# A change to a kernel

A Trainium2 kernel in raw Bass. Each change is traced through the code before it is run; then its result is given, and at the end why.

## The inputs

The reference program's inputs, by name, type and shape:

~~~text
x: float32 [4, 512, 256]
ctx_768: float32 [4, 64, 192]
L0_attn_Wq: float32 [256, 256]
L0_attn_Wk: float32 [256, 256]
L0_attn_Wv: float32 [256, 256]
L0_attn_Wo: float32 [256, 256]
L0_xattn_Wq: float32 [256, 1024]
L0_xattn_Wk: float32 [192, 1024]
L0_xattn_Wv: float32 [192, 1024]
L0_xattn_Wo: float32 [1024, 256]
L0_xattn_bo: float32 [256]
L0_ffn_router_w: float32 [8, 256]
L0_ffn_router_b: float32 [8]
L0_ffn_experts_inter: float32 [7, 256, 1024]
L0_ffn_experts_out: float32 [7, 1024, 256]
L1_attn_Wq: float32 [256, 256]
L1_attn_bq: float32 [256]
L1_attn_Wk: float32 [256, 256]
L1_attn_bk: float32 [256]
L1_attn_Wv: float32 [256, 256]
L1_attn_bv: float32 [256]
L1_attn_Wo: float32 [256, 256]
L1_attn_bo: float32 [256]
L1_xattn_Wq: float32 [256, 256]
L1_xattn_bq: float32 [256]
L1_xattn_Wkv: float32 [512, 192]
L1_xattn_bkv: float32 [512]
L1_xattn_Wo: float32 [256, 256]
L1_xattn_bo: float32 [256]
L1_ffn_wg: float32 [256, 8]
L1_ffn_w1: float32 [8, 256, 1024]
L1_ffn_b1: float32 [8, 1024]
L1_ffn_w2: float32 [8, 1024, 256]
L1_ffn_b2: float32 [8, 256]
L2_attn_W_in: float32 [1024, 256]
L2_attn_conv_w: float32 [512, 1, 4]
L2_attn_conv_b: float32 [512]
L2_attn_W_x: float32 [33, 512]
L2_attn_W_dt: float32 [512, 1]
L2_attn_b_dt: float32 [512]
L2_attn_A_log: float32 [16]
L2_attn_D_param: float32 [512]
L2_attn_W_out: float32 [256, 512]
L2_attn_ln_g: float32 [512]
L2_attn_ln_b: float32 [512]
L2_xattn_g_x: float32 [256]
L2_xattn_b_x: float32 [256]
L2_xattn_g_c: float32 [192]
L2_xattn_b_c: float32 [192]
L2_xattn_Wq: float32 [256, 1024]
L2_xattn_Wk: float32 [192, 1024]
L2_xattn_Wv: float32 [192, 1024]
L2_xattn_Wo: float32 [1024, 256]
L2_ffn_w_gate: float32 [768, 256]
L2_ffn_w_up: float32 [768, 256]
L2_ffn_w_down: float32 [256, 768]
L3_attn_A: float32 [64, 64]
L3_attn_B: float32 [64, 256]
L3_attn_C: float32 [256, 64]
L3_attn_gamma: float32 [256]
L3_attn_beta: float32 [256]
L3_xattn_Wq: float32 [256, 256]
L3_xattn_bq: float32 [256]
L3_xattn_Wk: float32 [192, 256]
L3_xattn_bk: float32 [256]
L3_xattn_Wv: float32 [192, 256]
L3_xattn_bv: float32 [256]
L3_xattn_Wo: float32 [256, 256]
L3_xattn_bo: float32 [256]
L3_ffn_w_gate: float32 [256, 8]
L3_ffn_w_expert: float32 [256, 256]
L3_ffn_b_expert: float32 [256]
~~~

## The kernel

This version passes the check below. Parts that the changes do not touch are left out, as marked.

~~~python
from contextlib import ExitStack
import concourse.bass as bass
from concourse import mybir
F32 = mybir.dt.float32
BF16 = mybir.dt.bfloat16
I32 = mybir.dt.int32
U32 = mybir.dt.uint32
ACT = mybir.ActivationFunctionType
ALU = mybir.AluOpType
AX = mybir.AxisListType.X
P = 128
BATCH, SEQ, DM = 4, 512, 256
TOK = BATCH * SEQ
TILES = TOK // P
QT = SEQ // P
KC = DM // P
HEADS = 16
BANK = 512
# ... lines 19 to 36 left out
    def sb(self, name, shape, dt=F32):
        return self.stack.enter_context(self.nc.sbuf_tensor(f"{self.prefix}_{name}", list(shape), dt))
    def ps(self, name, shape, dt=F32):
        return self.stack.enter_context(self.nc.psum_tensor(f"{self.prefix}_{name}", list(shape), dt))
    def sem(self, name):
        self.sems.append(self.nc.alloc_semaphore(f"{self.prefix}_{name}"))
        return self.sems[-1]
    def block(self):
        return self.nc.Block()
class Chain:
    def __init__(self, eng, sem, base=0):
        self.eng, self.sem, self.base, self.n = eng, sem, base, 0
    def step(self, ins):
        self.n += 1
        ins.then_inc(self.sem, 1)
        self.eng.wait_ge(self.sem, self.base + self.n)
def setup_constants(nc, S, c):
    c["ident"] = S.sb("ident", [P, P])
# ... lines 55 to 58 left out
        def _(pool):
            nc.gpsimd.memset(c["ident"][:], 0.0).then_inc(made, 1)
            nc.gpsimd.memset(c["ones"][:], 1.0).then_inc(made, 1)
            pool.wait_ge(made, 2)
            nc.gpsimd.affine_select(out=c["ident"][:], in_=c["ident"][:], compare_op=ALU.not_equal, fill=1.0,
                                    base=0, pattern=[[-1, P]], channel_multiplier=1).then_inc(made, 1)
            pool.wait_ge(made, 3)
def row_stats_to_affine(nc, ch, st, mean, rstd, tmp, half):
    ch.step(nc.vector.tensor_tensor(mean, st[:, :, 1], st[:, :, 4], ALU.add))
    ch.step(nc.vector.tensor_scalar(mean, mean, 0.5, None, ALU.mult))
    ch.step(nc.vector.tensor_tensor(tmp, st[:, :, 1], mean, ALU.subtract))
    ch.step(nc.vector.tensor_tensor(tmp, tmp, tmp, ALU.mult))
    ch.step(nc.vector.tensor_tensor(rstd, st[:, :, 2], st[:, :, 5], ALU.add))
    ch.step(nc.vector.tensor_scalar(rstd, rstd, 1.0 / (2 * half), LN_EPS, ALU.mult, ALU.add))
    ch.step(nc.vector.tensor_tensor(rstd, rstd, tmp, ALU.add))
# ... lines 74 to 76 left out
    def _(sp):
        for dst, src in loads[0::2]:
            sp.dma_start(dst, src).then_inc(loaded[0], 16)
        if loads:
            sp.wait_ge(loaded[0], 16 * len(loads[0::2]))
# ... lines 82 to 120 left out
            def _(pe):
                turn_blocks(nc, pe, groups, pt, c["ident"], loads, loaded, tr_ready, copied)
            @block.scalar
            def _(act):
                from_act(act)
                copy_blocks(act, nc.scalar.copy, groups, pt, tr_ready, copied[0], 0, 2)
                if loads[1::2]:
                    act.wait_ge(loaded[1], 16 * len(loads[1::2]))
            @block.vector
            def _(dve):
                copy_blocks(dve, nc.vector.tensor_copy, groups, pt, tr_ready, copied[1], 1, 2)
def normalise(nc, c, name, affine, loads, groups):
    x, xn, xnT, ident = c["x"], c["xn"], c["xnT"], c["ident"]
    rounds = 1 if affine is None else 2
    with Scope(nc, name) as S:
        st = S.sb("stats", [P, TILES, 6])
        mean, rstd, tmp = (S.sb(n, [P, TILES]) for n in ("mean", "rstd", "tmp"))
# ... lines 138 to 141 left out
        var_ready, std_ready, step = S.sem("var_ready"), S.sem("std_ready"), S.sem("step")
# ... lines 143 to 200 left out
HD = DM // HEADS
# ... lines 202 to 219 left out
def self_attention(nc, name, c, wts, given, window):
    x, xn, xnT = c["x"], c["xn"], c["xnT"]
# ... lines 222 to 230 left out
    WU = NU // QT
# ... lines 232 to 234 left out
    AT_NM, AT_TURN, AT_BACK, AT_Y, AT_LOAD = (1, 4, 6, 7, (3, 5)) if window else (3, 7, 11, 14, (8, 12))
    with Scope(nc, name) as S:
# ... lines 237 to 262 left out
        part = [S.sb(n, [P, 2 * KC, SEQ], BF16) for n in ("hi", "mid", "lo")]
# ... lines 264 to 278 left out
        A, B = Bank(S, "bank_a"), Bank(S, "bank_b")
# ... lines 280 to 295 left out
        with S.block() as block:
            @block.tensor
            def _(pe):
                def project(b, j):
                    bank, at = (A, 0) if j < KC else (B, 1)
                    qk_at[b, j] = bank, at, bank.take(pe)
                    for kc in range(KC):
                        ins = nc.tensor.matmul(m_ps[:, at, :], wqk[:, kc, j // KC, j % KC * P:(j % KC + 1) * P],
                                               xnT[:, kc, b * SEQ:(b + 1) * SEQ], start=kc == 0, stop=kc == KC - 1)
                    ins.then_inc(bank.ready, 1)
# ... lines 306 to 352 left out
                def weigh(n):
# ... lines 354 to 362 left out
                    q0, cols = (kt * P, prob_units[kt * WU][2]) if window else (0, SEQ)
# ... lines 364 to 373 left out
                        ins = nc.tensor.transpose(m_ps[:, 1, q * P:(q + 1) * P], o_raw[:, s % 2, q * P:(q + 1) * P], c["ident"][:])
# ... lines 375 to 380 left out
                            ins = nc.tensor.transpose(m_ps[:, at, q * P:(q + 1) * P], o_n[:, b % 2, q, k * P:(k + 1) * P], c["ident"][:])
# ... lines 382 to 410 left out
                for s in range(NG):
                    b, g = s // GROUPS, s % GROUPS
                    for i in range(NU):
# ... lines 414 to 427 left out
                        if i in AT_LOAD and b < 2:
                            half = AT_LOAD.index(i)
# ... lines 430 to 493 left out
                V.tensor_copy(identb[:], c["ident"][:]).then_inc(cleared, 1)
# ... lines 495 to 529 left out
            def _(act):
                E = nc.scalar
                def evacuate(b, j):
# ... lines 533 to 540 left out
                    scale = HD ** -0.5 if j < KC else 1.0
                    bias = bqk[:, j:j + 1] if given else 0.0
# ... lines 543 to 557 left out
                def copy_out(s):
                    act.wait_ge(pv_done, (s + 1) * QT)
                    if s >= 2:
                        act.wait_ge(B.ready, turn_at[s - 2])
                    E.copy(o_raw[:, s % 2, :], o_ps[:]).then_inc(o_copied, 1)
# ... lines 563 to 586 left out
            def _(pool):
                G = nc.gpsimd
# ... lines 589 to 687 left out
CT = CTOK // P
CK = ((0, P), (P, CD - P))
HK = HEADS * CTX
def cross_attention(nc, name, c, wts, dh, out_in=False, norm_ctx=False, clamp=None):
    x, xnT, ident, ones = c["x"], c["xnT"], c["ident"], c["ones"]
# ... lines 693 to 697 left out
    with Scope(nc, name) as S:
# ... lines 699 to 704 left out
        flag = S.sb("flag", [P, 1], I32) if guarded else None
        with Scope(nc, name + "p") as W:
# ... lines 707 to 727 left out
            with Scope(nc, name + "r") as R:
# ... lines 729 to 774 left out
                if norm_ctx:
                    st, mean, rstd, tmp = R.sb("st", [P, CT, 6]), R.sb("mean", [P, CT]), R.sb("rstd", [P, CT]), R.sb("tmp", [P, CT])
                    step, var_ready, std_ready = R.sem("step"), R.sem("var_ready"), R.sem("std_ready")
# ... lines 778 to 793 left out
                        def _(act):
                            act.wait_ge(var_ready, 1)
                            nc.scalar.activation(tmp[:], tmp[:], ACT.Sqrt).then_inc(std_ready, 1)
            if norm_ctx:
                prepare(nc, name + "c", c, [], turn_ctx)
            with Scope(nc, name + "k") as R:
                kv_ps = R.ps("kv_ps", [P, 4, BANK])
                kv_ready, kv_free = R.sem("kv_ready"), R.sem("kv_free")
                with R.block() as block:
# ... lines 803 to 812 left out
                    def _(dve):
                        for j in range(2 * NC):
                            n, cc = j // NC, j % NC
                            dve.wait_ge(kv_ready, j + 1)
                            scale = dh ** -0.5 if n == 0 else 1.0
# ... lines 818 to 844 left out
                    def _(pool):
                        for b in range(BATCH):
                            if b >= 2:
                                pool.wait_ge(vo_ready, b - 1)
                            diagonal(nc.gpsimd, b, 1).then_inc(v_diag_ready, 1)
# ... lines 850 to 908 left out
                            ch.step(v.tensor_reduce(sums[:, 2 * BATCH:], c["xn"][:].rearrange("p t n -> p (t n)"), AX, ALU.add))
# ... lines 910 to 930 left out
        t_ps = S.ps("t_ps", [P, HK])
# ... lines 932 to 954 left out
        def run(eng, program, if_nan=False):
# ... lines 956 to 961 left out
        with S.block() as block:
# ... lines 963 to 978 left out
            def _(pe):
                def program():
                    pe.sem_inc(pT_ready, 2)
                    def scores(b, q, t):
                        pe.wait_ge(x_staged, t + 1)
                        pe.wait_ge(shifted_ready, t + 1)
                        for half in range(2):
                            cols = bass.ts(half, BANK)
# ... lines 987 to 1088 left out
NE = 8
BIG = 1 << 20
def route(nc, S, name, c, gate_w, gate_b, transposed, choices, capacity, dropped_expert=None):
    xnT, ident, ones = c["xnT"], c["ident"], c["ones"]
    T3 = [P, TILES, NE]
    res = {n: [S.sb(f"{n}{j}", [P, TILES]) for j in range(choices)] for n in ("weight", "keep", "slot")}
    with Scope(nc, name) as R:
# ... lines 1096 to 1103 left out
        bias = None
        if gate_b is not None:
            bias = R.sb("bias", [P, NE])
# ... lines 1107 to 1116 left out
        before = R.sb("before", [P, P])
        lg_ready, shifted_ready, exp_ready, mask_ready, counts_ready, step, made = (R.sem(n) for n in (
            "lg_ready", "shifted_ready", "exp_ready", "mask_ready", "counts_ready", "step", "made"))
# ... lines 1120 to 1125 left out
            def _(pool):
                nc.gpsimd.iota(number[:], pattern=[[1, NE]], base=0, channel_multiplier=0,
                               allow_small_or_imprecise_dtypes=True).then_inc(made, 1)
                nc.gpsimd.memset(before[:], 1.0).then_inc(made, 1)
                pool.wait_ge(made, 2)
                nc.gpsimd.affine_select(out=before[:], in_=before[:], compare_op=ALU.is_ge, fill=0.0, base=-1,
                                        pattern=[[1, P]], channel_multiplier=-1).then_inc(made, 1)
# ... lines 1133 to 1145 left out
            def _(act):
                act.wait_ge(shifted_ready, 1)
                nc.scalar.activation(probs[:], logits[:], ACT.Exp).then_inc(exp_ready, 1)
# ... lines 1149 to 1219 left out
def gated_linear(nc, name, c, wts, capacity):
    x, xnT = c["x"], c["xnT"]
    with Scope(nc, name) as S:
# ... lines 1223 to 1227 left out
        scale, biased = S.sb("scale", [P, TILES]), S.sb("biased", [P, 2, DM])
        y_ready, y_read, step = S.sem("y_ready"), S.sem("y_read"), S.sem("step")
        with S.block() as block:
            @block.tensor
            def _(pe):
                for t in range(TILES):
                    if t >= 4:
                        pe.wait_ge(y_read, t - 3)
                    for k in range(KC):
                        ins = nc.tensor.matmul(y_ps[:, t % 4, 0:DM], xnT[:, k, t * P:(t + 1) * P], w[:, k, :], start=k == 0, stop=k == KC - 1)
                    ins.then_inc(y_ready, 1)
# ... lines 1239 to 1250 left out
def mixture(nc, name, c, wts, n_exp, choices, disp, eout, filled):
    x, xn, ident, ones = c["x"], c["xn"], c["ident"], c["ones"]
# ... lines 1253 to 1260 left out
    with Scope(nc, name) as S:
# ... lines 1262 to 1270 left out
        b1_sb = None if l0 else S.sb("b1", [P, NE, HC])
# ... lines 1272 to 1290 left out
        t_ps = S.ps("t_ps", [P, KC, cap])
# ... lines 1292 to 1305 left out
        with S.block() as block:
# ... lines 1307 to 1431 left out
            def _(act):
                def body(e, u, turn):
                    for m in range(0, HC, 2):
                        act.wait_ge(h_ready, e * HC + (m + 1))
                        bias = 0.0 if l0 else b1_sb[:, bass.ds(e, 1), m]
# ... lines 1437 to 1442 left out
def quantised_ffn(nc, name, c, wts):
    x, xn, xnT, ident, ones = c["x"], c["xn"], c["xnT"], c["ident"], c["ones"]
    FF = 768
    FC = FF // P
    QB = 32
    with Scope(nc, name) as S:
# ... lines 1449 to 1459 left out
            step = R.sem("step")
# ... lines 1461 to 1482 left out
        up, gate = S.sb("up", [P, FC, TOK]), S.sb("gate", [P, FC, TOK])
        scratch = xn[:].rearrange("p t n -> p (t n)").rearrange("p (u n) -> p u n", u=2)
        QN = 5
# ... lines 1486 to 1488 left out
        scale = S.sb("scale", [P, QN, 2])
# ... lines 1490 to 1493 left out
         y_ready, y_added) = (S.sem(n) for n in ("step", "peak_ready", "row_ps_ready", "row_ready", "all_ready", "x_quantised", "ff_ready",
                                                 "ff_copied", "rounded", "sig_ready", "o_ready", "y_ready", "y_added"))
# ... lines 1496 to 1613 left out
def state_space(nc, name, c, wts):
    x, xn, xnT, ident = c["x"], c["xn"], c["xnT"], c["ident"]
    NS = 64
    ROUNDS = 9
    with Scope(nc, name) as S:
# ... lines 1619 to 1626 left out
                def _(dve):
                    nc.vector.memset(bT[:], 0.0)
                    nc.vector.memset(pw[:], 0.0)
# ... lines 1630 to 1641 left out
        with S.block() as block:
# ... lines 1643 to 1670 left out
            def _(dve):
                dve.wait_ge(u_ready, 1)
                nc.vector.tensor_copy(X[:], u_ps[:]).then_inc(added, 1)
                for r in range(ROUNDS):
                    s = 1 << r
                    dve.wait_ge(u_ready, r + 2)
                    nc.vector.tensor_tensor(X[:, :, s:], X[:, :, s:], u_ps[:, :, 0:SEQ - s], ALU.add).then_inc(added, 1)
            @block.scalar
            def _(act):
                for r in range(ROUNDS - 1):
                    act.wait_ge(p_ready, r + 1)
                    nc.scalar.copy(pw[:, (r + 1) % 2], p_ps[:, :, 0:P]).then_inc(p_copied, 1)
                for t in range(TILES):
                    act.wait_ge(y_ready, t + 1)
                    nc.scalar.activation(xn[:, t, :], y_ps[:, t % 4, 0:DM], ACT.Gelu).then_inc(y_free, 1)
        st, mean, rstd, tmp = S.sb("st", [P, TILES, 6]), S.sb("mean", [P, TILES]), S.sb("rstd", [P, TILES]), S.sb("tmp", [P, TILES])
# ... lines 1687 to 1689 left out
        step, var_ready, std_ready = S.sem("step"), S.sem("var_ready"), S.sem("std_ready")
        with S.block() as block:
            @block.vector
            def _(dve):
# ... lines 1694 to 1698 left out
                v.tensor_copy(tmp[:], rstd[:]).then_inc(var_ready, 1)
                dve.wait_ge(std_ready, 1)
# ... lines 1701 to 1713 left out
            def _(act):
                act.wait_ge(var_ready, 1)
                nc.scalar.activation(tmp[:], tmp[:], ACT.Sqrt).then_inc(std_ready, 1)
def selective_scan(nc, name, c, wts):
    x, xn, xnT, ident, ones = c["x"], c["xn"], c["xnT"], c["ident"], c["ones"]
    DI, NST, TAPS = 512, 16, 4
    C4 = DI // P
    NX = 2 * NST + 1
    with Scope(nc, name) as S:
        winT = S.sb("winT", [P, KC, 2 * DI])
        wxT = S.sb("wxT", [P, C4, NX])
        woutT = S.sb("woutT", [P, C4, DM])
        cols = S.sb("cols", [P, 6, C4])
        conv_w = S.sb("conv_w", [P, C4, TAPS])
        A = S.sb("A", [P, NST])
        sel = S.sb("sel", [P, 2 * NST, P], BF16)
        hmax = S.sb("hmax", [P, BATCH * NST * 2 + 1])
        flag_f, flag = S.sb("flag_f", [P, 2]), S.sb("flag", [P, 1], I32)
        with Scope(nc, name + "w") as R:
            raw_in, raw_out, raw_x = R.sb("raw_in", [P, 8, DM]), R.sb("raw_out", [P, KC, DI]), R.sb("raw_x", [NX, DI])
            made, a_ready = R.sem("made"), R.sem("a_ready")
            loads = [(raw_in[:], wts["W_in"].rearrange("(t p) d -> p t d", p=P)), (raw_out[:], wts["W_out"].rearrange("(t p) d -> p t d", p=P)),
                     (raw_x[0:NX - 1], wts["W_x"][1:NX]), (raw_x[NX - 1:NX], wts["W_x"][0:1]),
                     (cols[:, 5, :], wts["W_dt"].rearrange("(c p) o -> p (c o)", p=P)),
                     (conv_w[:], wts["conv_w"].rearrange("(c p) o k -> p c (o k)", p=P)),
                     (A[:], wts["A_log"][None, :].to_broadcast([P, NST]))]
            for j, n in enumerate(("conv_b", "b_dt", "D_param", "ln_g", "ln_b")):
                loads.append((cols[:, j, :], wts[n].rearrange("(c p) -> p c", p=P)))
            jobs = [(winT[:, k, t * P:(t + 1) * P], raw_in[:, t, k * P:(k + 1) * P]) for t in range(8) for k in range(KC)]
            jobs += [(wxT[:, k, :], raw_x[:, k * P:(k + 1) * P]) for k in range(C4)]
            jobs += [(woutT[:, k, t * P:(t + 1) * P], raw_out[:, t, k * P:(k + 1) * P]) for t in range(KC) for k in range(C4)]
            with nc.allow_non_contiguous_dma(reason="per-channel vectors"):
                prepare(nc, name + "t", c, loads, jobs)
            with R.block() as block:
                @block.gpsimd
                def _(pool):
                    ch = Chain(pool, made)
                    ch.step(nc.gpsimd.memset(sel[:], 0.0))
                    for n in range(3):
                        ch.step(nc.gpsimd.affine_select(out=sel[:], in_=sel[:], compare_op=ALU.not_equal, fill=1.0, base=-2 * NST * n,
                                                        pattern=[[-1, 2 * NST], [0, P]], channel_multiplier=1))
                @block.vector
                def _(dve):
                    nc.vector.memset(hmax[:], 0.0)
                    nc.vector.tensor_scalar(A[:], A[:], 5.0, None, ALU.min).then_inc(a_ready, 1)
                    dve.wait_ge(a_ready, 2)
                    nc.vector.tensor_scalar(A[:], A[:], -1.0, None, ALU.mult)
                @block.scalar
                def _(act):
# ... lines 1763 to 1770 stand in the diff
        one_pass = dict(nc=nc, c=c, T=T, ps=(big, b_ps, c_ps), w=(winT, wxT, woutT, cols, conv_w, A, sel), hmax=hmax,
                        gate_dram=gate_dram, dims=(DI, NST, TAPS, C4, NX))
        with S.block() as block:
            @block.vector
            def _(dve):
                nc.vector.memset(T["xd3"][:], 0.0)
        with Scope(nc, name + "f") as F:
            scan_pass(F, name + "f", flag=None, **one_pass)
        with Scope(nc, name + "g") as F:
            step, summed, bad = F.sem("step"), F.sem("summed"), F.sem("bad")
            with F.block() as block:
                @block.vector
                def _(dve):
                    ch, v = Chain(dve, step), nc.vector
                    ch.step(v.tensor_reduce(flag_f[:, 0:1], A[:], AX, ALU.max, apply_absolute_value=True))
                    ch.step(v.tensor_scalar(flag_f[:, 0:1], flag_f[:, 0:1], 1.99, 1e35, ALU.is_gt, ALU.mult))
                    ch.step(v.tensor_copy(hmax[:, BATCH * NST * 2:], flag_f[:, 0:1]))
                    ch.step(v.tensor_reduce(flag_f[:, 0:1], hmax[:], AX, ALU.max))
                    v.tensor_scalar(flag_f[:, 1:2], flag_f[:, 0:1], EXP_70, None, ALU.is_gt).then_inc(bad, 1)
                    dve.wait_ge(summed, 1)
                    ch.step(v.tensor_scalar(flag[:], b_ps[:, 0, 0:1], 0.5, None, ALU.is_gt))
                @block.tensor
                def _(pe):
                    pe.wait_ge(bad, 1)
                    nc.tensor.matmul(b_ps[:, 0, 0:1], ones[:], flag_f[:, 1:2], start=True, stop=True).then_inc(summed, 1)
        with Scope(nc, name + "s") as F:
            scan_pass(F, name + "s", flag=flag, **one_pass)
        with S.block() as block:
            @block.vector
            def _(dve):
                nc.vector.tensor_tensor(x[:], x[:], xn[:], ALU.add)
def scan_pass(F, name, nc, c, T, ps, w, hmax, gate_dram, dims, flag):
    def run(eng, program):
        if flag is None:
            program()
# ... lines 1806 to 1812 stand in the diff
    xnT = c["xnT"]
    winT, wxT, woutT, cols, conv_w, A, sel = w
    big, b_ps, c_ps = ps
    DI, NST, TAPS, C4, NX = dims
    u, dt, xd, xd3 = T["u"], T["dt"], T["rs"][0:NX], T["xd3"]
    xc = T["h"][:].rearrange("p a c t -> p (a c t)")[:, 0:C4 * (SEQ + TAPS - 1)].rearrange("p (c t) -> p c t", c=C4)
    conv, gate, pre, softplus = T["w"][:, 0], T["w"][:, 1], T["dA"][:, 0], T["dA"][:, 1]
    CONV_B, B_DT, W_DT = 0, 1, 5
    NR = 2 * NST
    (xc_ready, z_ready, xc_read, z_done, z_stored, conv_ready, u_ready, xd_ready, xd_copied, split_done, dt_ps_ready, pre_ready, sp_ready,
     conv_step, split_step, dt_step, act_step, taken) = (G.sem(n) for n in (
         "xc_ready", "z_ready", "xc_read", "z_done", "z_stored", "conv_ready", "u_ready", "xd_ready", "xd_copied", "split_done",
         "dt_ps_ready", "pre_ready", "sp_ready", "conv_step", "split_step", "dt_step", "act_step", "taken"))
    def batches(eng, first, both, last):
        first(0)
        both(0)
        with eng.Fori(1, BATCH - 1) as b:
            both(b)
        last(BATCH - 1)
    with G.block() as block:
        @block.tensor
        def _(pe):
            def project(b, half):
                for m in range(half * C4, (half + 1) * C4):
                    if half:
                        pe.wait_ge(xc_read, b * C4 + (m - C4 + 1))
                    elif not (isinstance(b, int) and b == 0):
                        pe.wait_ge(z_done, b * C4 + (m - C4 + 1))
                    for k in range(KC):
                        ins = nc.tensor.matmul(big[:, m % C4, :], winT[:, k, m * P:(m + 1) * P], xnT[:, k, bass.ds(b * SEQ, SEQ)],
                                               start=k == 0, stop=k == KC - 1)
                    ins.then_inc(z_ready if half else xc_ready, 1)
# ... lines 1845 to 1849 left out
            def steps(b):
                pe.wait_ge(xd_copied, b + 1)
                pe.wait_ge(pre_ready, b + 1)
                nc.tensor.matmul(b_ps[:, 0, :], c["ones"][NX - 1:NX, :], xd[NX - 1:NX, :], start=True, stop=True).then_inc(dt_ps_ready, 1)
# ... lines 1854 to 1871 left out
        def _(dve):
            V = nc.vector
            def convolve(b, m):
                ch = Chain(dve, conv_step, b * (C4 * (TAPS - 1)) + m * (TAPS - 1))
                dve.wait_ge(xc_ready, b * C4 + (m + 1))
                V.tensor_copy(xc[:, m, TAPS - 1:], big[:, m, :]).then_inc(xc_read, 1)
# ... lines 1878 to 1899 left out
            def bias(b):
# ... lines 1901 to 1934 left out
        def _(act):
            E = nc.scalar
# ... lines 1937 to 1965 left out
        def _(sp):
            def program():
                with sp.Fori(0, BATCH) as b:
                    sp.wait_ge(z_done, b * C4 + C4)
                    sp.dma_start(gate_dram[bass.ds(b, 1)].rearrange("b p c t -> p (b c) t"), gate).then_inc(z_stored, 16)
                sp.wait_ge(z_stored, 16 * BATCH + 16)
            run(sp, program)
def scan_states(G, nc, c, T, ps, w, hmax, gate_dram, dims, exact, run):
    ident = c["ident"]
    winT, wxT, woutT, cols, conv_w, A, sel = w
    big, b_ps, c_ps = ps
    DI, NST, TAPS, C4, NX = dims
    u_all, dt_all, dtu, xd3, dA, wd, rs = (T[n] for n in ("u", "dt", "dtu", "xd3", "dA", "w", "rs"))
    h_all, c_sb = T["h"], c["xn"][:, 0:2 * SEQ // DM, :].rearrange("p a b -> p (a b)").rearrange("p (n t) -> p n t", t=SEQ)
    WIDE = [P, C4, SEQ]
    (brow_ready, crow_ready, w_ready, clipped, dA_ready, scan_done, h_ready, c_copied, hC_ready, acc_done, y_copied, dtu_ready, exact_step,
     aexp, taken) = (G.sem(n) for n in (
# ... lines 1983 to 1986 left out
    with G.block() as block:
        @block.tensor
        def _(pe):
            def program():
                pe.sem_inc(acc_done, 2)
                with pe.Fori(0, BATCH) as b:
                    xd_b = xd3[:, bass.ds(b, 1), :].rearrange("p b t -> p (b t)")
                    def b_row(n):
                        pe.wait_ge(w_ready, b * NST + (n + 1))
                        nc.tensor.matmul(b_ps[:, n % 2, :], sel[:, n, :], xd_b, start=True, stop=True).then_inc(brow_ready, 1)
                    def c_row(n):
                        pe.wait_ge(c_copied, b * NST + (n + 1))
                        nc.tensor.matmul(c_ps[:, n % 2, :], sel[:, NST + n, :], xd_b, start=True, stop=True).then_inc(crow_ready, 1)
# ... lines 2000 to 2003 left out
                    pe.wait_ge(y_copied, b + 1)
                    for n in range(NST):
# ... lines 2006 to 2009 left out
                        pe.wait_ge(hC_ready, b * NST + (n + 3))
                        for k in range(C4):
                            ins = nc.tensor.matmul(big[:, k, :], ident[:], dA[:, n % 3, k, :], start=n == 0, stop=n == NST - 1)
                        ins.then_inc(acc_done, 1)
            run(pe, program)
        @block.vector
        def _(dve):
            V = nc.vector
            def program():
                dve.sem_inc(w_ready, 2)
                with dve.Fori(0, BATCH) as b:
                    V.tensor_tensor(dtu[:], at(dt_all, b), at(u_all, b), ALU.mult).then_inc(dtu_ready, 1)
                    dve.wait_ge(dtu_ready, b + 1)
                    def drive(n):
                        dve.wait_ge(brow_ready, b * NST + (n + 1))
                        V.tensor_tensor(wd[:, n % 2], dtu[:], b_ps[:, n % 2, None, :].to_broadcast(WIDE), ALU.mult).then_inc(w_ready, 1)
                        dve.wait_ge(w_ready, b * NST + (n + 3))
                        V.tensor_scalar(wd[:, n % 2], wd[:, n % 2], 10.0, -10.0, ALU.min, ALU.max).then_inc(clipped, 1)
                    def scan(n):
                        dAn, wn, h = dA[:, n % 3], wd[:, n % 2], h_all[:, n % 2]
                        dve.wait_ge(clipped, b * NST + (n + 1))
                        dve.wait_ge(dA_ready, b * NST + (n + 1))
                        dve.wait_ge(hC_ready, b * NST + (n + 1))
# ... lines 2033 to 2036 left out
                        with dve.Fori(1, SEQ) as t:
                            st = Chain(dve, exact_step, (b * NST + n) * (3 * (SEQ - 1)) + (t - 1) * 3)
# ... lines 2039 to 2042 left out
                        V.tensor_copy(rs[:, 0:1], rs[:, 0:1]).then_inc(h_ready, 1)
# ... lines 2044 to 2050 left out
        def _(pool):
            def program():
                pool.sem_inc(hC_ready, 2)
                with pool.Fori(0, BATCH) as b:
                    for n in range(NST):
                        pool.wait_ge(c_copied, b * NST + (n + 3))
                        pool.wait_ge(h_ready, b * NST + (n + 1))
                        nc.gpsimd.tensor_tensor(dA[:, n % 3], h_all[:, n % 2], c_sb[:, n % 2, None, :].to_broadcast(WIDE),
                                                ALU.mult).then_inc(hC_ready, 1)
            run(pool, program)
        @block.scalar
        def _(act):
            E = nc.scalar
            def program():
                act.sem_inc(y_copied, 1)
                act.sem_inc(c_copied, 2)
                with act.Fori(0, BATCH) as b:
                    for n in range(NST):
                        act.wait_ge(acc_done, b * NST + (max(n - 2, 0) + 2))
                        act.sem_inc(taken, 1)
                        E.activation(dA[:, n % 3], at(dt_all, b), ACT.Exp, scale=A[:, n:n + 1]).then_inc(aexp, 1)
                        act.wait_ge(aexp, b * NST + (n + 1))
                        E.mul(dA[:, n % 3, :, 0], dA[:, n % 3, :, 0], 0.0).then_inc(dA_ready, 1)
                        act.wait_ge(crow_ready, b * NST + (n + 1))
                        act.wait_ge(hC_ready, b * NST + (n + 1))
                        E.copy(c_sb[:, n % 2, :], c_ps[:, n % 2, :]).then_inc(c_copied, 1)
                    act.wait_ge(dtu_ready, b + 1)
                    act.wait_ge(acc_done, b * NST + (NST + 2))
                    act.sem_inc(taken, 1)
                    E.copy(at(dt_all, b), big[:]).then_inc(y_copied, 1)
            run(act, program)
# ... lines 2082 to 2096 stand in the diff
            def b_row(i):
# ... lines 2098 to 2122 stand in the diff
            def drive(i):
                b = i // NST
                if i % NST == 0:
                    if b:
                        dve.wait_ge(w_ready, i)
# ... lines 2128 to 2186 stand in the diff
    big, b_ps, c_ps = ps
    DI, NST, TAPS, C4, NX = dims
    u_all, y_all, rs, sq, gate = T["u"], T["dt"], T["rs"], T["dA"][:, 0], T["w"]
    y_done = T["dA"][:, 1]
    D_PAR, LN_G, LN_B = 2, 3, 4
    WIDE = [P, C4, SEQ]
    (mean_ready, centred, sq_ready, var_ready, v_ready, std_ready, yf_ready, delta_ready, delta_copied, gate_in,
     dstep, taken) = (G.sem(n) for n in (
         "mean_ready", "centred", "sq_ready", "var_ready", "v_ready", "std_ready", "yf_ready", "delta_ready", "delta_copied",
         "gate_in", "dstep", "taken"))
    def at(a, b):
        return a[:, bass.ds(b, 1)].rearrange("p b c t -> p (b c) t")
    def batches(eng, first, both, last):
        first(0)
        with eng.Fori(0, BATCH - 2) as b:
            both(b)
        both(BATCH - 2)
        last(BATCH - 1)
    with G.block() as block:
        @block.tensor
        def _(pe):
            def mean(b):
                pe.wait_ge(centred, b + 1)
                for k in range(C4):
                    ins = nc.tensor.matmul(b_ps[:, 0, :], ones[:], y_all[:, bass.ds(b, 1), k, :].rearrange("p b t -> p (b t)"),
                                           start=k == 0, stop=k == C4 - 1)
                ins.then_inc(mean_ready, 1)
            def variance(b):
# ... lines 2215 to 2218 left out
                ins.then_inc(var_ready, 1)
            def project(b):
                pe.wait_ge(yf_ready, b + 1)
                for q in range(QT):
                    pe.wait_ge(delta_copied, b * QT + (q + 1))
                    for k in range(C4):
                        ins = nc.tensor.matmul(big[:, q, 0:DM], y_done[:, k, q * P:(q + 1) * P], woutT[:, k, :], start=k == 0, stop=k == C4 - 1)
                    ins.then_inc(delta_ready, 1)
# ... lines 2227 to 2240 left out
        def _(dve):
# ... lines 2242 to 2249 left out
            def finish(b):
                ch = Chain(dve, dstep, b * STEPS)
                dve.wait_ge(std_ready, b + 1)
                ch.step(V.reciprocal(rs[:], rs[:]))
                dve.wait_ge(delta_ready, b * QT + 1)
# ... lines 2255 to 2262 left out
                dve.wait_ge(gate_in, b * 16 + 16)
                V.tensor_tensor(y, y, gate[:, 0], ALU.mult).then_inc(yf_ready, 1)
            def variance(b):
                dve.wait_ge(var_ready, b + 1)
                V.tensor_scalar(rs[:], b_ps[:, 1, :], 1.0 / DI, LN_EPS, ALU.mult, ALU.add).then_inc(v_ready, 1)
# ... lines 2268 to 2274 left out
            def program():
                dve.sem_inc(v_ready, 1)
                dve.sem_inc(delta_ready, 1)
# ... lines 2278 to 2280 left out
        def _(act):
            E = nc.scalar
            def square(b):
                act.wait_ge(centred, b + 2)
                if not (isinstance(b, int) and b == 0):
                    act.wait_ge(var_ready, b)
                act.sem_inc(taken, 1)
                E.activation(sq, at(y_all, b), ACT.Square).then_inc(sq_ready, 1)
            def root(b):
                act.wait_ge(v_ready, b + 2)
                E.activation(rs[:], rs[:], ACT.Sqrt).then_inc(std_ready, 1)
            def copy_out(b):
                for q in range(QT):
                    act.wait_ge(delta_ready, b * QT + (q + 2))
                    E.copy(xn[:, b * QT + q, :], big[:, q, 0:DM]).then_inc(delta_copied, 1)
# ... lines 2296 to 2307 left out
        def _(sp):
            def program():
                sp.dma_start(gate[:, 0], gate_dram[0]).then_inc(gate_in, 16)
                with sp.Fori(1, BATCH) as b:
                    sp.wait_ge(yf_ready, b)
                    sp.dma_start(gate[:, 0], gate_dram[bass.ds(b, 1)].rearrange("b p c t -> p (b c) t")).then_inc(gate_in, 16)
            run(sp, program)
# ... lines 2315 to 2326 left out
        def _(dve):
            nc.vector.memset(zeros[:], 0.0).then_inc(zeroed, 1)
        @block.scalar
        def _(act):
            act.wait_ge(zeroed, 1)
            for n in range(2):
                disp, _, filled = c[f"moe{n}"]
                act.dma_start(disp.rearrange("(t p) d -> p t d", p=P),
                              zeros[:, None, :].to_broadcast([P, disp.shape[0] // P, DM])).then_inc(filled, 16)
# ... lines 2336 to 2343 left out
        c["xn"] = S.sb("xn", [P, TILES, DM])
# ... lines 2345 to 2353 left out
            def _(sp):
                for q in range(4):
                    sp.dma_start(c["x"][:, 4 * q:4 * q + 4, :], x_dram[:, 4 * q:4 * q + 4, :]).then_inc(x_loaded, 16)
                sp.wait_ge(x_loaded, 64)
# ... lines 2358 to 2396 left out
            def _(sp):
                for q in range(4):
                    sp.dma_start(out_dram[:, 4 * q:4 * q + 4, :], c["x"][:, 4 * q:4 * q + 4, :]).then_inc(x_stored, 16)
                sp.wait_ge(x_stored, 64)
                for n in range(2):
                    sp.wait_ge(c[f"moe{n}"][2], 16)
# ... lines 2403 to 2419 left out
~~~

## The check

Each version is built for the chip and then run in the instruction-level simulator with its race detector on. The run must end, and the outputs must be finite and agree with the reference within bounds. A version can fail by a data race, a semaphore race, a deadlock, NaN or inf, wrong values, a read of memory that it has not written, or a refusal by the build. The simulator fills memory that was never written with NaN and refuses most reads of bytes that still belong to an earlier tile.

## Change 1, to the kernel above

~~~diff
--- before.py
+++ after.py
@@ -1763,8 +1763,9 @@
                     act.wait_ge(a_ready, 1)
                     nc.scalar.activation(A[:], A[:], ACT.Exp).then_inc(a_ready, 1)
         T = {n: S.sb(n, shape) for n, shape in dict(
-            u=[P, BATCH, C4, SEQ], dt=[P, BATCH, C4, SEQ], dtu=[P, C4, SEQ], dA=[P, 3, C4, SEQ], w=[P, 2, C4, SEQ],
+            u=[P, BATCH, C4, SEQ], dt=[P, BATCH, C4, SEQ], dtu=[P, C4, SEQ], aw=[P, 5, C4, SEQ],
             h=[P, 2, C4, SEQ], rs=[P, SEQ]).items()}
+        T["dA"], T["w"] = T["aw"][:, 0:3], T["aw"][:, 3:5]
         T["xd3"] = S.sb("xd3", [P, BATCH, SEQ], BF16)
         gate_dram = nc.dram_tensor(f"{name}_gate", [BATCH, P, C4, SEQ], F32, kind="Internal").ap()
         big, b_ps, c_ps = S.ps("big", [P, 4, BANK]), S.ps("b_ps", [P, 2, BANK]), S.ps("c_ps", [P, 2, BANK])
@@ -1806,7 +1807,7 @@
             return
         with eng.If(eng.value_load(flag[0:1, 0:1], min_val=0, max_val=1) != 0):
             program()
-    for part, block in (("i", scan_inputs), ("r", scan_states if flag is not None else scan_fast), ("o", scan_outputs)):
+    for part, block in (("i", scan_inputs), ("r", scan_states if flag is not None else scan_fast), ("o", scan_outputs if flag is not None else scan_close)):
         with Scope(nc, name + part) as G:
             block(G, nc, c, T, ps, w, hmax, gate_dram, dims, flag is not None, run)
 def scan_inputs(G, nc, c, T, ps, w, hmax, gate_dram, dims, exact, run):
@@ -2082,15 +2083,21 @@
 def scan_fast(G, nc, c, T, ps, w, hmax, gate_dram, dims, exact, run):
     ident, xn = c["ident"], c["xn"]
     winT, wxT, woutT, cols, conv_w, A, sel = w
-    big, b_ps, c_ps = ps
+    acc, b_ps, t_ps = ps
     DI, NST, TAPS, C4, NX = dims
-    u_all, dt_all, dtu, xd3, dA, wd, h_all = (T[n] for n in ("u", "dt", "dtu", "xd3", "dA", "w", "h"))
-    c_sb = xn[:, 0:4, :].rearrange("p a b -> p (a b)").rearrange("p (n t) -> p n t", t=SEQ)
-    seen = xn[:, 4:8, :].rearrange("p a b -> p (a b)").rearrange("p (j c t) -> p j c t", j=2, c=C4)
+    u_all, dt_all, dtu, xd3, h_all = (T[n] for n in ("u", "dt", "dtu", "xd3", "h"))
+    dA, wd = T["aw"][:, 0:2], T["aw"][:, 2:5]
+    seen = xn[:, 0:4, :].rearrange("p a b -> p (a b)").rearrange("p (j c t) -> p j c t", j=2, c=C4)
+    hCT = xn[:, 8:16, :].rearrange("p a b -> p (a b)").rearrange("p (n t) -> p n t", t=DI)
     WIDE = [P, C4, SEQ]
     N = BATCH * NST
-    brow_ready, crow_ready, w_ready, clipped, dA_made, dA_ready, h_ready, c_copied, hC_ready, acc_done, y_copied, dtu_ready, checked = (G.sem(n) for n in (
-        "brow_ready", "crow_ready", "w_ready", "clipped", "dA_made", "dA_ready", "h_ready", "c_copied", "hC_ready", "acc_done", "y_copied", "dtu_ready", "checked"))
+    ct = G.sb("ct", [P, 2, QT, NST])
+    brow_ready, w_ready, clipped, dA_made, dA_ready, h_ready, t_ready, ct_ready, hC_ready, acc_done, y_copied, dtu_ready, checked = (G.sem(n) for n in (
+        "brow_ready", "w_ready", "clipped", "dA_made", "dA_ready", "h_ready", "t_ready", "ct_ready", "hC_ready", "acc_done", "y_copied", "dtu_ready", "checked"))
+    def turn_use(i, tb):
+        return QT * i + tb + i // NST + 1
+    def columns_use(b):
+        return QT * NST * b + b
     with G.block() as block:
         @block.tensor
         def _(pe):
@@ -2098,25 +2105,52 @@
                 if i >= 2:
                     pe.wait_ge(w_ready, i - 1)
                 nc.tensor.matmul(b_ps[:, i % 2, :], sel[:, i % NST, :], xd3[:, i // NST, :], start=True, stop=True).then_inc(brow_ready, 1)
-            def c_row(i):
-                if i >= 2:
-                    pe.wait_ge(c_copied, i - 1)
-                nc.tensor.matmul(c_ps[:, i % 2, :], sel[:, NST + i % NST, :], xd3[:, i // NST, :], start=True, stop=True).then_inc(crow_ready, 1)
+            def columns(b):
+                r = columns_use(b)
+                if b:
+                    pe.wait_ge(hC_ready, QT * NST * b - 1)
+                for tb in range(QT):
+                    for k in range(C4):
+                        ins = nc.tensor.matmul(t_ps[:, r % 2, tb * NST:(tb + 1) * NST], u_all[:, b, k, tb * P:(tb + 1) * P], wxT[:, k, NST:2 * NST],
+                                               start=k == 0, stop=k == C4 - 1)
+                ins.then_inc(t_ready, 1)
+            def turn(i, tb):
+                b, r = i // NST, turn_use(i, tb)
+                if i % NST == 0 and tb < 2:
+                    if tb == 1:
+                        pe.wait_ge(ct_ready, b + 1)
+                    elif b:
+                        pe.wait_ge(hC_ready, QT * i)
+                else:
+                    pe.wait_ge(hC_ready, QT * i + tb - 1)
+                pe.wait_ge(h_ready, i + 1)
+                for k in range(C4):
+                    ins = nc.tensor.transpose(t_ps[:, r % 2, k * P:(k + 1) * P], h_all[:, i % 2, k, tb * P:(tb + 1) * P], ident[:])
+                ins.then_inc(t_ready, 1)
+            def gather(i, tb):
+                n = i % NST
+                if n == 0 and i and tb == 0:
+                    pe.wait_ge(y_copied, i // NST)
+                pe.wait_ge(hC_ready, QT * i + tb + 1)
+                nc.tensor.matmul(acc[:, tb, :], ident[:], hCT[:, tb, :], start=n == 0, stop=n == NST - 1).then_inc(acc_done, 1)
             for i in range(2):
                 b_row(i)
-                c_row(i)
-            b_row(2)
             for i in range(N):
-                if i + 3 < N:
-                    b_row(i + 3)
                 if i + 2 < N:
-                    c_row(i + 2)
-                if i % NST == 0 and i:
-                    pe.wait_ge(y_copied, i // NST)
-                pe.wait_ge(hC_ready, i + 1)
-                for k in range(C4):
-                    ins = nc.tensor.matmul(big[:, k, :], ident[:], dA[:, i % 3, k, :], start=i % NST == 0, stop=i % NST == NST - 1)
-                ins.then_inc(acc_done, 1)
+                    b_row(i + 2)
+                if i % NST == 0:
+                    columns(i // NST)
+                turn(i, 0)
+                turn(i, 1)
+                if i:
+                    gather(i - 1, 2)
+                    gather(i - 1, 3)
+                turn(i, 2)
+                gather(i, 0)
+                turn(i, 3)
+                gather(i, 1)
+            gather(N - 1, 2)
+            gather(N - 1, 3)
         @block.vector
         def _(dve):
             V = nc.vector
@@ -2128,59 +2162,173 @@
                     V.tensor_tensor(dtu[:], dt_all[:, b], u_all[:, b], ALU.mult).then_inc(dtu_ready, 1)
                     dve.wait_ge(dtu_ready, b + 1)
                 dve.wait_ge(brow_ready, i + 1)
-                if i >= 2:
-                    dve.wait_ge(h_ready, i - 1)
-                V.tensor_tensor(wd[:, i % 2], dtu[:], b_ps[:, i % 2, None, :].to_broadcast(WIDE), ALU.mult).then_inc(w_ready, 1)
+                if i >= 3:
+                    dve.wait_ge(h_ready, i - 2)
+                V.tensor_tensor(wd[:, i % 3], dtu[:], b_ps[:, i % 2, None, :].to_broadcast(WIDE), ALU.mult).then_inc(w_ready, 1)
+            def clip(i):
                 dve.wait_ge(w_ready, i + 1)
-                V.tensor_scalar(wd[:, i % 2], wd[:, i % 2], 10.0, -10.0, ALU.min, ALU.max).then_inc(clipped, 1)
+                V.tensor_scalar(wd[:, i % 3], wd[:, i % 3], 10.0, -10.0, ALU.min, ALU.max).then_inc(clipped, 1)
             def scan(i):
                 dve.wait_ge(clipped, i + 1)
                 dve.wait_ge(dA_ready, i + 1)
                 if i >= 2:
-                    dve.wait_ge(hC_ready, i - 1)
+                    dve.wait_ge(t_ready, turn_use(i - 2, QT - 1) + 1)
                     dve.wait_ge(checked, i - 1)
-                V.tensor_tensor_scan(out=h_all[:, i % 2].rearrange("p c t -> p (c t)"), data0=dA[:, i % 3].rearrange("p c t -> p (c t)"),
-                                     data1=wd[:, i % 2].rearrange("p c t -> p (c t)"), initial=0.0, op0=ALU.mult, op1=ALU.add).then_inc(h_ready, 1)
+                V.tensor_tensor_scan(out=h_all[:, i % 2].rearrange("p c t -> p (c t)"), data0=dA[:, i % 2].rearrange("p c t -> p (c t)"),
+                                     data1=wd[:, i % 3].rearrange("p c t -> p (c t)"), initial=0.0, op0=ALU.mult, op1=ALU.add).then_inc(h_ready, 1)
             drive(0)
+            drive(1)
+            clip(0)
             for i in range(N):
+                if i + 2 < N:
+                    drive(i + 2)
                 if i + 1 < N:
-                    drive(i + 1)
+                    clip(i + 1)
                 scan(i)
         @block.gpsimd
         def _(pool):
-            G_ = nc.gpsimd
             for i in range(N):
-                pool.wait_ge(c_copied, i + 1)
-                pool.wait_ge(h_ready, i + 1)
-                G_.tensor_tensor(dA[:, i % 3], h_all[:, i % 2], c_sb[:, i % 2, None, :].to_broadcast(WIDE), ALU.mult).then_inc(hC_ready, 1)
+                pool.wait_ge(dA_made, i + 1)
+                nc.gpsimd.memset(dA[:, i % 2, :, 0:1], 0.0).then_inc(dA_ready, 1)
         @block.scalar
         def _(act):
             E = nc.scalar
+            def decay(i):
+                b, n = i // NST, i % NST
+                if i >= 2:
+                    act.wait_ge(h_ready, i - 1)
+                E.activation(dA[:, i % 2], dt_all[:, b], ACT.Exp, scale=A[:, n:n + 1]).then_inc(dA_made, 1)
+            def weigh(i, tb):
+                b, n, r = i // NST, i % NST, turn_use(i, tb)
+                act.wait_ge(t_ready, r + 1)
+                if i:
+                    act.wait_ge(acc_done, QT * (i - 1) + tb + 1)
+                E.activation(hCT[:, tb, :], t_ps[:, r % 2, :], ACT.Copy, scale=ct[:, b % 2, tb, n:n + 1]).then_inc(hC_ready, 1)
             def check(i):
-                act.wait_ge(h_ready, i + 1)
                 if i:
                     act.wait_ge(checked, i)
                 E.activation(seen[:, 0], h_all[:, i % 2, :, 0:SEQ:4], ACT.Exp, accum_out=hmax[:, 2 * i:2 * i + 1])
                 E.activation(seen[:, 1], h_all[:, i % 2, :, 0:SEQ:4], ACT.Exp, scale=-1.0, accum_out=hmax[:, 2 * i + 1:2 * i + 2]).then_inc(checked, 1)
+            def copy_out(b):
+                act.wait_ge(acc_done, QT * NST * (b + 1))
+                act.wait_ge(dtu_ready, b + 1)
+                E.copy(dt_all[:, b], acc[:]).then_inc(y_copied, 1)
+            decay(0)
+            decay(1)
             for i in range(N):
-                b, n = i // NST, i % NST
-                if i >= 3:
-                    act.wait_ge(acc_done, i - 2)
-                if n == 2 and b:
-                    E.copy(dt_all[:, b - 1], big[:]).then_inc(y_copied, 1)
-                E.activation(dA[:, i % 3], dt_all[:, b], ACT.Exp, scale=A[:, n:n + 1]).then_inc(dA_made, 1)
-                act.wait_ge(dA_made, i + 1)
-                E.mul(dA[:, i % 3, :, 0], dA[:, i % 3, :, 0], 0.0).then_inc(dA_ready, 1)
-                act.wait_ge(crow_ready, i + 1)
-                if i >= 2:
-                    act.wait_ge(hC_ready, i - 1)
-                E.copy(c_sb[:, i % 2, :], c_ps[:, i % 2, :]).then_inc(c_copied, 1)
-                if i >= 2:
-                    check(i - 2)
-            check(N - 2)
-            check(N - 1)
-            act.wait_ge(acc_done, N)
-            E.copy(dt_all[:, BATCH - 1], big[:]).then_inc(y_copied, 1)
+                b = i // NST
+                if i % NST == 0:
+                    act.wait_ge(t_ready, columns_use(b) + 1)
+                    E.copy(ct[:, b % 2].rearrange("p q n -> p (q n)"), t_ps[:, columns_use(b) % 2, 0:QT * NST]).then_inc(ct_ready, 1)
+                    act.wait_ge(ct_ready, b + 1)
+                weigh(i, 0)
+                weigh(i, 1)
+                if i % NST == 0 and b:
+                    copy_out(b - 1)
+                if i + 2 < N:
+                    decay(i + 2)
+                weigh(i, 2)
+                weigh(i, 3)
+                check(i)
+            copy_out(BATCH - 1)
+def scan_close(G, nc, c, T, ps, w, hmax, gate_dram, dims, exact, run):
+    xn, ident = c["xn"], c["ident"]
+    winT, wxT, woutT, cols, conv_w, A, sel = w
+    yT, d_ps, _ = ps
+    DI, NST, TAPS, C4, NX = dims
+    u_all, y_all = T["u"], T["dt"]
+    done, gate = T["aw"][:, 0:2], T["aw"][:, 2:4]
+    D_PAR, LN_G, LN_B = 2, 3, 4
+    st = G.sb("st", [P, TILES, 6])
+    mean, rstd, tmp = (G.sb(n, [P, TILES]) for n in ("mean", "rstd", "tmp"))
+    step, var_ready, std_ready, stats_ready, skip_ready, normed, yT_ready, mixed, gated, delta_ready, delta_copied, gate_in = (G.sem(n) for n in (
+        "step", "var_ready", "std_ready", "stats_ready", "skip_ready", "normed", "yT_ready", "mixed", "gated", "delta_ready", "delta_copied", "gate_in"))
+    PARTS = ((0, 1), (1, BATCH))
+    with G.block() as block:
+        @block.tensor
+        def _(pe):
+            def turn(b):
+                for k in range(C4):
+                    if b:
+                        pe.wait_ge(mixed, (b - 1) * C4 + k + 1)
+                    for q in range(QT):
+                        pe.wait_ge(normed, b * QT + q + 1)
+                        ins = nc.tensor.transpose(yT[:, k, q * P:(q + 1) * P], y_all[:, b, q, k * P:(k + 1) * P], ident[:])
+                    ins.then_inc(yT_ready, 1)
+            def project(b):
+                pe.wait_ge(gated, b + 1)
+                for q in range(QT):
+                    if b and q % 2 == 0:
+                        pe.wait_ge(delta_copied, (b - 1) * 2 + q // 2 + 1)
+                    for k in range(C4):
+                        ins = nc.tensor.matmul(d_ps[:, q // 2, q % 2 * DM:(q % 2 + 1) * DM], done[:, b % 2, k, q * P:(q + 1) * P], woutT[:, k, :],
+                                               start=k == 0, stop=k == C4 - 1)
+                    if q % 2:
+                        ins.then_inc(delta_ready, 1)
+            turn(0)
+            for b in range(BATCH):
+                if b + 1 < BATCH:
+                    turn(b + 1)
+                project(b)
+        @block.vector
+        def _(dve):
+            V = nc.vector
+            ch = Chain(dve, step)
+            for p, (b0, b1) in enumerate(PARTS):
+                lo, hi = b0 * QT, b1 * QT
+                for i in range(lo, hi):
+                    ins = V.bn_stats(st[:, i, :], y_all[:, i // QT, i % QT, :])
+                ch.step(ins)
+                row_stats_to_affine(nc, ch, st[:, lo:hi], mean[:, lo:hi], rstd[:, lo:hi], tmp[:, lo:hi], DI // 2)
+                V.tensor_copy(tmp[:, lo:hi], rstd[:, lo:hi]).then_inc(var_ready, 1)
+                dve.wait_ge(std_ready, p + 1)
+                ch.step(V.reciprocal(rstd[:, lo:hi], tmp[:, lo:hi]))
+                V.scalar_tensor_tensor(out=mean[:, lo:hi], in0=mean[:, lo:hi], scalar=-1.0, in1=rstd[:, lo:hi], op0=ALU.mult, op1=ALU.mult).then_inc(stats_ready, 1)
+            for b in range(BATCH):
+                dve.wait_ge(skip_ready, b + 1)
+                if b >= 2:
+                    dve.wait_ge(delta_ready, (b - 1) * 2)
+                for k in range(C4):
+                    dve.wait_ge(yT_ready, b * C4 + k + 1)
+                    V.scalar_tensor_tensor(out=done[:, b % 2, k], in0=yT[:, k, :], scalar=cols[:, LN_G, k:k + 1], in1=u_all[:, b, k],
+                                           op0=ALU.mult, op1=ALU.add).then_inc(mixed, 1)
+                dve.wait_ge(mixed, (b + 1) * C4)
+                dve.wait_ge(gate_in, 16 * b + 16)
+                V.tensor_tensor(done[:, b % 2], done[:, b % 2], gate[:, b % 2], ALU.mult).then_inc(gated, 1)
+        @block.scalar
+        def _(act):
+            E = nc.scalar
+            def skip(b):
+                for k in range(C4):
+                    ins = E.activation(u_all[:, b, k], u_all[:, b, k], ACT.Identity, scale=cols[:, D_PAR, k:k + 1], bias=cols[:, LN_B, k:k + 1])
+                ins.then_inc(skip_ready, 1)
+            def norm(b):
+                for q in range(QT):
+                    i = b * QT + q
+                    E.activation(y_all[:, b, q], y_all[:, b, q], ACT.Identity, scale=rstd[:, i:i + 1], bias=mean[:, i:i + 1]).then_inc(normed, 1)
+            def copy_out(b):
+                for half in range(2):
+                    act.wait_ge(delta_ready, 2 * b + half + 1)
+                    t = b * QT + 2 * half
+                    E.copy(xn[:, t:t + 2, :], d_ps[:, half, :].rearrange("p (t n) -> p t n", n=DM)).then_inc(delta_copied, 1)
+            skip(0)
+            for p, (b0, b1) in enumerate(PARTS):
+                act.wait_ge(var_ready, p + 1)
+                E.activation(tmp[:, b0 * QT:b1 * QT], tmp[:, b0 * QT:b1 * QT], ACT.Sqrt).then_inc(std_ready, 1)
+                act.wait_ge(stats_ready, p + 1)
+                norm(b0)
+                skip(b0 + 1)
+            norm(2)
+            skip(3)
+            norm(3)
+            for b in range(BATCH):
+                copy_out(b)
+        @block.sync
+        def _(sp):
+            for b in range(BATCH):
+                if b >= 2:
+                    sp.wait_ge(gated, b - 1)
+                sp.dma_start(gate[:, b % 2], gate_dram[b]).then_inc(gate_in, 16)
 def scan_outputs(G, nc, c, T, ps, w, hmax, gate_dram, dims, exact, run):
     xn, ones = c["xn"], c["ones"]
     winT, wxT, woutT, cols, conv_w, A, sel = w
~~~

### Trace

1. Diff in order.
 - `T`: `dA`/`w` become views of `aw` [P,5,C4,SEQ], the same bytes.
 - `scan_pass`: the flagless pass ends in `scan_close`.
 - `scan_fast` setup: `dA` = aw 0:2, `wd` = aw 2:5, `hCT` = xn tiles 8:16, new `ct`; `t_ready` and `ct_ready` replace `crow_ready` and `c_copied`.
 - PE: `columns`, `turn`, `gather` over `t_ps` (2 banks) and `acc` (4 banks).
 - DVE: three `wd` slots, separate `clip`. Pool: `memset` of dA column 0. ACT: `decay`, `weigh`, `copy_out`.
 - `scan_close`: new block with `done`, `gate`, `yT`, `d_ps` and twelve semaphores.

2. Views. `T["aw"][:, 0:3]` and `[:, 3:5]` have three and two slots, as the old tensors had. `hCT` is 8*256 = 2048 = 4*512 elements; `seen` is 4*256 = 1024 = 2*4*128, on disjoint tiles. `ct` adds 512 bytes per partition.

3. Does the turn numbering match the increments of `t_ready`? columns(0) is use 0, turn(0,0) is 1, turn(15,3) is 60+3+0+1 = 64, columns(1) is 65, turn(16,0) is 66. Each use increments once, so the wait for r+1 is exact, and banks alternate by r%2.

4. Are banks of `t_ps` reused too early? For turn(5,2), r=23; use 21 is turn(5,0), whose weigh makes `hC_ready` 21, and the wait is 20+2-1 = 21. For turn(16,0), use 64 is turn(15,3), and the wait is 64. turn(16,1) follows columns(1) in its bank and waits `ct_ready` 2. columns(1) waits 63, which is weigh(15,2). All match. Within `columns`, groups tb=0..3 run one after another; by the Trainium skill on PSUM, a new start clears written bits, not data, so finished groups stay intact.

5. Is `hCT` overwritten before it is gathered? PE gathers in order (i,0),(i,1),(i,2),(i,3), so weigh(i,tb) waiting `acc_done` 4(i-1)+tb+1 is gather(i-1,tb). Gather waits `hC_ready` 4i+tb+1, its own weigh. Closed both ways.

6. Cycle at i=16? ACT does weigh(16,0), weigh(16,1), then `copy_out(0)` waiting `acc_done` 64. PE does turn(16,0), turn(16,1), gather(15,2), gather(15,3), reaching 64, then turn(16,2), and waits `y_copied` 1 at gather(16,0). ACT supplies that before weigh(16,2), so there is no cycle. At the end gather(63,3) gives 256, the count `copy_out(3)` waits for.

7. DVE and ACT slots. drive(i) waits `h_ready` i-2, the end of scan(i-3), for three slots. decay(i) waits `h_ready` i-1, the end of scan(i-2), for two. The Pool memset follows `dA_made` i+1 and scan waits `dA_ready` i+1. For i=2, scan waits `t_ready` turn_use(0,3)+1 = 5 and `checked` 1 before overwriting h slot 0. `check(i)` lost its own `h_ready` wait, but weigh(i,3) waited on turn(i,3), which waited `h_ready` i+1. b_row(i) waits `w_ready` i-1, drive(i-2). Closed. dA column 0 spans all C4 chunks, so the scan resets at each.

8. Values. wxT columns 16:32 are the C rows of W_x, since `raw_x` puts row 0 last. u as stationary gives tokens on partitions, the layout that `ct` uses as a scale. `acc` is [token, tb, channel], and `scan_close` reads `y_all[:, b, q, k*P:...]` that way. `copy_out(b)` also waits `dtu_ready` b+1, so DVE has read dt.

9. `scan_close`, PE and ACT. turn(1) at bank k waits `mixed` k+1. project(0) waits `gated` 1, and project(1) at q=0 waits `delta_copied` 1. DVE at b=2 waits `delta_ready` 2, which is project(0). PE runs turn(0), turn(1), project(0), turn(2), so no cycle. norm(1) follows `stats_ready` 2, after DVE read every y batch. ACT's skip order is 0,1,2,3, matching `skip_ready` b+1. The scalar_tensor_tensor has one PSUM input. Closed.

10. `gate_in`. SP runs
 `if b >= 2: sp.wait_ge(gated, b - 1)`
 `sp.dma_start(gate[:, b % 2], gate_dram[b]).then_inc(gate_in, 16)`.
 At b=0 and b=1 there is no wait, so two DMAs are in flight, both adding to `gate_in`. DVE at b=0 waits `gate_in` 16. Can DMA 1's increments help meet it?

11. The Trainium skill on DMA says that each participating engine posts its own +1 as its share lands, that completion is not FIFO per issuing engine, and that two in-flight DMAs sharing one semaphore can satisfy a partial wait early. Thus 16 can be, say, 12 from DMA 0 and 4 from DMA 1, with part of gate slot 0 not landed when `V.tensor_tensor(done[:, 0], ..., gate[:, 0], ...)` reads it. Does some other wait order them? Before that wait DVE waits only on `skip_ready`, `yT_ready` and `mixed`, none from SP or a DMA. Nothing holds DMA 1 back until DMA 0 completes.

12. The next trip has the same form: DMA 2 is issued after `gated` 1, which proves only `gate_in` >= 16, and DVE then waits 32 while DMA 1 may be unfinished. By contrast `scan_outputs` issues load b after `yf_ready` b, which followed `gate_in` b*16: one load in flight. The printed x loads wait only for the whole total, 64. The new ping-pong departs from both.

13. Weighing. `scan_fast` counts close, and no cycle or uninitialised read appears. The remaining fault is structural and present on every schedule: the wait for `gate_in` 16 can be met by increments of two unordered DMAs. The resulting early read of `gate` is the same fault seen from memory, but the wait itself is reported first. The forecast is a semaphore race on `gate_in` in `scan_close`.

Verdict before the run: it fails with a semaphore race (chance of passing: 13 in 100).

### Result

The version failed with a semaphore race.

~~~text
SemaphoreRace: DVE (I-17617) waits for semaphore $162 l2sfo_gate_in >= 16, which can be met by SP (I-17714) (incremented it to 16) and also by SP (I-17715) (incremented it to 32): on hardware the wait may pass after either.
~~~

## Trying a fix

Steps 10 to 12 found this. I-17617 on DVE is the wait for `gate_in` >= 16 at b = 0; I-17714 and I-17715 on SP are loads 0 and 1. One semaphore per gate slot removes both the b = 0 race and its b = 1, b = 2 repeats while keeping prefetch.

~~~diff
--- before.py
+++ after.py
@@ -2244,4 +2244,5 @@
     step, var_ready, std_ready, stats_ready, skip_ready, normed, yT_ready, mixed, gated, delta_ready, delta_copied, gate_in = (G.sem(n) for n in (
         "step", "var_ready", "std_ready", "stats_ready", "skip_ready", "normed", "yT_ready", "mixed", "gated", "delta_ready", "delta_copied", "gate_in"))
+    gate_in = [gate_in, G.sem("gate_in_odd")]
     PARTS = ((0, 1), (1, BATCH))
     with G.block() as block:
@@ -2294,5 +2295,5 @@
                                            op0=ALU.mult, op1=ALU.add).then_inc(mixed, 1)
                 dve.wait_ge(mixed, (b + 1) * C4)
-                dve.wait_ge(gate_in, 16 * b + 16)
+                dve.wait_ge(gate_in[b % 2], 16 * (b // 2) + 16)
                 V.tensor_tensor(done[:, b % 2], done[:, b % 2], gate[:, b % 2], ALU.mult).then_inc(gated, 1)
         @block.scalar
@@ -2329,5 +2330,5 @@
                 if b >= 2:
                     sp.wait_ge(gated, b - 1)
-                sp.dma_start(gate[:, b % 2], gate_dram[b]).then_inc(gate_in, 16)
+                sp.dma_start(gate[:, b % 2], gate_dram[b]).then_inc(gate_in[b % 2], 16)
 def scan_outputs(G, nc, c, T, ps, w, hmax, gate_dram, dims, exact, run):
     xn, ones = c["xn"], c["ones"]
~~~

Batches 0 to 3 now wait for 16, 16, 32 and 32 on alternating semaphores. Load 2 follows `gated` 1 and load 3 follows `gated` 2, each after the earlier wait on its own semaphore, so no uncounted increment can help. The patch costs one more semaphore in this scope. The main risk is a later fault in `scan_close` or wrong values that the stopped run could not show; the traced counts close. Chance of passing: 87 in 100.

The patched version passed the check.

The pass confirms that with a count for each slot the race detector accepts the waits at 16 and 32, and that the fault which stopped the first run hid no second one that the check sees; the patched version was not run on a chip. The patch cures the fault: each wait now counts only loads of its own slot. It gives up nothing of the change: both slots are still filled ahead, at the price of one semaphore.

## Why change 1 failed

The deciding rule is in the Trainium skill on DMA: up to 16 engines each post their own +1, so two DMAs in flight on one semaphore can fill a partial count. Before the change the flagless pass also ended in `scan_outputs`, where `sp.wait_ge(yf_ready, b)` left one load in flight.

A chip could be harmed too (not run): part of `gate[:, 0]` could be read before it lands, a hazard the skill reports as seen on trn2.

The trace in hindsight. The forecast was right. Steps 10 and 11 decided it, and both hold; step 12 adds the same form one trip later, while the message names the wait for 16 alone. Recounting the uses, banks, slots and totals, 64 and 256 among them, agrees with the code. Step 11's list of the waits before DVE's first `gate_in` wait leaves out `step` and `std_ready`; DVE and ACT raise those, so they do not order the loads either. The pass of the patched version fits the closings of steps 2 to 9 in the simulator, since it changes only the gate semaphores. It does not settle them for a chip. Step 8's reading of the C rows rests partly on the unseen layout of `W_x`, though `sel[:, NST + n, :]` supports it.

To carry over. When one DMA buffer becomes two slots filled ahead, count the loads in flight per semaphore: a wait below their combined total can be filled by the later load. Check that each slot has its own semaphore and is loaded again only after the wait for its earlier load, that each load is issued only after the previous one was waited for, or that the wait takes the whole total of the loads in flight.
